# A change to a kernel

A Trainium2 kernel in raw Bass for eight cores. Each change is traced through the code before it is run; then its result is given, and at the end why.

## The inputs

The reference program's inputs, by name, type and shape, before any split over the cores:

~~~text
L0_attn_hidden_states: float32 [4, 4096, 1024]
L0_attn_Wqkv_kernel: float32 [1024, 3072]
L0_attn_Wqkv_bias: float32 [3072]
L0_attn_Wo_kernel: float32 [1024, 1024]
L0_attn_Wo_bias: float32 [1024]
L0_attn_rope_cache: float32 [256, 32, 2]
L0_ffn_W_r: float32 [1024, 1024]
L0_ffn_W_k: float32 [1024, 1024]
L0_ffn_W_v: float32 [1024, 1024]
L0_ffn_mu_r: float32 [1024]
L0_ffn_mu_k: float32 [1024]
~~~

## The kernel

This version passes the check below. Parts that the changes do not touch are left out, as marked.

~~~python
import numpy as np
import ml_dtypes
import concourse.bass as bass
import concourse.mybir as mybir
from concourse.bass_utils import run_bass_kernel_spmd
from contextlib import ExitStack
F32 = mybir.dt.float32
F16 = mybir.dt.float16
BF16 = mybir.dt.bfloat16
AF = mybir.ActivationFunctionType
ALU = mybir.AluOpType
AX = mybir.AxisListType
AP = bass.AP
NH, HD, DM = 16, 64, 1024
NT = 18
FIRST, LAST = 2, 17
GROUPS = {1: [[0, 1], [2, 3, 4, 5], [6, 7, 8, 9], [10, 11, 12, 13], [14, 15, 16, 17]],
          3: [[2, 3], [4, 5, 6, 7], [8, 9, 10, 11], [12, 13, 14, 15], [16, 17]]}
BLOCKS = {1: ["k0", "r0", "k1", "v0", "r1", "v1", "k2", "r2", "v2", "k3", "r3", "v3", "k4", "r4", "v4"],
          3: ["k0", "r0", "v0", "k1", "r1", "v1", "k2", "r2", "v2", "k3", "r3", "v3", "k4", "r4", "v4"]}
# ... lines 21 to 27 stand in the diff
        n, kn = 0, {"k": 0, "r": 0, "v": 0}
        for b in BLOCKS[st]:
            kind, g = b[0], int(b[1:])
            subs = range(8) if kind == "k" else [(i, js) for i in range(len(GROUPS[st][g])) for js in range(2)]
            for s in subs:
                order[st, kind, g, s] = n
                kind_no[st, kind, g, s] = kn[kind]
                n += 1
                kn[kind] += 1
        for kind in "krv":
            kind_no[st, kind, "all"] = kn[kind]
    return order, kind_no
UN, UK = units_of_ffn()
ORDER_KIND = {st: [None] * sum(1 for key in UN if key[0] == st) for st in GROUPS}
for _key, _n in UN.items():
    ORDER_KIND[_key[0]][_n] = (_key[1], UK[_key])
LN_LIST = [(1, t) for t in range(NT)] + [(2, t) for t in range(8)] + [(2, "H")] + [(2, t) for t in range(8, NT)]
LN_LIST += [(3, t) for t in range(FIRST, LAST + 1)]
LN = {key: n for n, key in enumerate(LN_LIST)}
PE_TRANSPOSED = 6
def tp_of(key):
    n = LN[key]
    if n < PE_TRANSPOSED:
        return "tev", n + 1
    return f"tp{n % 2}", 16 * ((n - PE_TRANSPOSED) // 2 + 1)
def slot(ph, t):
    return t % 8 if ph == 1 else (t + 2) % 8
def slot_counts(plan):
    count, at = [0] * 8, {}
    for ph, t in plan:
        count[slot(ph, t)] += 16
        at[ph, t] = count[slot(ph, t)]
    return at
BY_POOL = [(2, t) for t in range(NT)] + [(3, t) for t in range(FIRST, FIRST + 8)]
LD = slot_counts([(1, t) for t in range(NT)] + [(3, t) for t in range(FIRST + 8, LAST + 1)])
LD.update(slot_counts(BY_POOL))
STO = slot_counts([(1, t) for t in range(NT)] + [(3, t) for t in range(FIRST, LAST + 1)])
STO.update(slot_counts([(2, t) for t in range(FIRST, LAST + 1)]))
# ... lines 66 to 70 left out
def units_of_step(t):
# ... lines 72 to 79 left out
    if 1 <= t - 4 <= LAST:
# ... lines 81 to 84 left out
U2, EA, EO = {}, {}, {}
U2_LIST = []
for _t in range(STEPS):
    for _u in units_of_step(_t):
        if _u is not None:
            key = (_t,) + _u
            U2[key] = len(U2_LIST)
            U2_LIST.append(key)
            if _u[0] in "bo":
                EO[key] = len(EO) + 1
            else:
                EA[key] = len(EA) + 1
def kv_slot(t):
# ... lines 98 to 106 stand in the diff
    x0_d = dt("x0", [NT * 128, DM], F32, kind="ExternalInput").ap()
    wqkv_d = dt("wqkv", [DM, 3 * DM], F32, kind="ExternalInput").ap()
    wqkvb_d = dt("wqkvb", [1, 3 * DM], F32, kind="ExternalInput").ap()
    bvt_d = dt("bvt", [128, 8], F32, kind="ExternalInput").ap()
    wo_d = dt("wo", [DM, DM], F32, kind="ExternalInput").ap()
    wob_d = dt("wob", [1, DM], F32, kind="ExternalInput").ap()
    wr_d = dt("wr", [DM, DM], F32, kind="ExternalInput").ap()
    wk_d = dt("wk", [DM, DM], F32, kind="ExternalInput").ap()
    wv_d = dt("wv", [DM, DM], F32, kind="ExternalInput").ap()
    mu_d = dt("mu", [128, 16], F32, kind="ExternalInput").ap()
    cs_d = dt("cs", [128, 2, 3, 64], F32, kind="ExternalInput").ap()
    ident_d = dt("identx", [128, 128], F16, kind="ExternalInput").ap()
    gates_d = dt("gates", [128, 3, 256], BF16, kind="ExternalInput").ap()
    bsel_d = dt("bsel", [128, 1], F32, kind="ExternalInput").ap()
    out_d = dt("out", [16 * 128, DM], F32, kind="ExternalOutput").ap()
    xscr = dt("xscr", [NT * 128, DM], F32).ap()
    nscr = dt("nscr", [NT + 1, 256], F32).ap()
# ... lines 124 to 130 stand in the diff
    gates_sb = sb("gates_sb", [128, 3, 256], BF16)
    mu_sb = sb("mu_sb", [128, 16], F32)
    negmu = sb("negmu", [128, 16], F32)
    bsel_sb = sb("bsel_sb", [128, 1], F32)
    bns = sb("bns", [128, 2, 12], F32)
    mv = sb("mv", [128, 4, 4], F32)
    consts = sb("consts", [128, 2], F32)
    hcol = sb("hcol", [128, 8], F16)
    knq = sb("knq", [128, NT + 1, 2], F32)
    nall = sb("nall", [128, 128, 2], F32)
    kq = sb("kq", [128, NT + 1, 2], F32)
    cb = sb("cb", [128, NT], F32)
    cbt = sb("cbt", [128, 2], F32)
    nrm = sb("nrm", [128, NH], F32)
# ... lines 145 to 162 stand in the diff
    with ExitStack() as s2:
        for n, s, d in ATT_TILES:
            att[n] = s2.enter_context(nc.sbuf_tensor(n, s, d))
    pj = st.enter_context(nc.psum_tensor("pj", [128, 2, 512], F32))
    pv = st.enter_context(nc.psum_tensor("pv", [128, 2, 512], F32))
    sc = st.enter_context(nc.psum_tensor("sc", [128, 2, 1024], F32))
    def bank(st_, n):
        b = (n + (2 if st_ == 3 else 0)) % 8
        if b < 2:
            return pj[:, b, :]
# ... lines 173 to 179 stand in the diff
        names += [f"{n}_{stg}" for n in ("pc", "mxk", "mxr", "mk", "mr", "mv", "ek", "er", "sq", "ev", "rd")]
    names += ["mu", "ea", "eo", "kb", "qb", "rk", "rq", "sqk", "sqq", "one", "kn", "qn", "nw", "nr", "kq", "cb", "zero",
# ... lines 182 to 198 stand in the diff
            s = n % 4
            g.wait_ge(S["stt"], n + 1)
# ... lines 201 to 224 stand in the diff
        for gr in (2, 3, 4):
# ... lines 226 to 237 stand in the diff
            g.wait_ge(S[sto_sem(1, t)], STO[1, t])
            load(2, t)
        for t in range(2):
            rstd(LN[2, t])
# ... lines 242 to 251 stand in the diff
            g.wait_ge(S[sto_sem(1, t)], STO[1, t])
            load(2, t)
        def stabiliser(i):
            a, b, c = window(i)
            g.wait_ge(S["kq"], i + 2)
            step(g.tensor_scalar(cbt[:, 0:1], kq[:, a, 0:1], kq[:, b, 0:1], kq[:, c, 0:1], ALU.max, ALU.max))
            g.wait_ge(S["pl"], own[0])
            step(g.tensor_tensor(cbt[:, 1:2], cbt[:, 0:1], kq[:, i + 1, 1:2], ALU.mult))
            g.wait_ge(S["pl"], own[0])
# ... lines 261 to 271 stand in the diff
            if FIRST <= t - 5 <= LAST:
                j = t - 5
                g.wait_ge(S["eo"], EO[t - 1, "o", 1])
# ... lines 275 to 281 stand in the diff
            if t == 18:
                for u in (2, 3):
                    rstd(LN[3, u])
            if t == 19:
                for u in (4, 5):
                    rstd(LN[3, u])
            if 1 <= t - 2 <= LAST:
# ... lines 289 to 292 left out
            if t >= 15:
                g.wait_ge(S[sto_sem(2, t - 5)], STO[2, t - 5])
                g.wait_ge(S[sto_sem(2, t - 13)], STO[2, t - 13])
                load(3, t - 13)
            if t == 6:
# ... lines 298 to 314 stand in the diff
        g.wait_ge(S[sto_sem(2, 9)], STO[2, 9])
# ... lines 316 to 324 stand in the diff
            src = x0_d if ph == 1 else xscr
            y.dma_start(xtile(ph, t), src[t * 128:(t + 1) * 128, :]).then_inc(S[ld_sem(ph, t)], 16)
        def ffn_transpose(stg, t):
            p = next(i for i, pr in enumerate(PAIRS[stg]) if t in pr[1])
            o = 16 + 128 * PAIRS[stg][p][1].index(t)
            y.wait_ge(S["ap"], LN[stg, t] + 1)
# ... lines 331 to 333 left out
            y.dma_start(lnf[:, p % 2, :, o:o + 128], ln_tm[:, LN[stg, t] % 2, :], transpose=True
                        ).then_inc(S[tp_of((stg, t))[0]], 16)
        def ffn_store(stg, t):
            g = next(i for i, tl in enumerate(GROUPS[stg]) if t in tl)
            y.wait_ge(S[f"rd_{stg}"], UK[stg, "v", g, (GROUPS[stg][g].index(t), 1)] + 1)
            dst = xscr[t * 128:(t + 1) * 128, :] if stg == 1 else out_d[(t - FIRST) * 128:(t - FIRST + 1) * 128, :]
            y.dma_start(dst, xtile(stg, t)).then_inc(S[sto_sem(stg, t)], 16)
# ... lines 341 to 345 left out
        def ffn_sync(stg):
            for g in range(len(GROUPS[stg])):
                for t in GROUPS[stg][g]:
                    ffn_store(stg, t)
                for t in GROUPS[stg][g]:
                    if t + 8 <= LAST:
# ... lines 352 to 355 left out
                if stg == 1 and g == 3:
                    for t in range(2):
                        y.wait_ge(S["ap"], LN[2, t] + 1)
                        if t == 0:
                            y.wait_ge(S["mxr_1"], len(PAIRS[1]))
                        y.dma_start(att["ln2fm"][:, t % 2, :, :], ln_tm[:, LN[2, t] % 2, :], transpose=True
                                    ).then_inc(S[tp_of((2, t))[0]], 16)
        ffn_sync(1)
        for t in range(STEPS):
            if 1 <= t <= NT + 1:
# ... lines 366 to 368 left out
                y.dma_start(nall[:, :, :], AP(nscr.tensor, 256 * (t - 1), [[0, 128], [2, 128], [1, 2]])
                            ).then_inc(S["nr"], 16)
            if t >= 1 and t + 1 < NT:
                y.wait_ge(S["ap"], LN[2, t + 1] + 1)
                y.wait_ge(S["mu"], U2[t - 1, "v", 1] + 1)
                y.dma_start(att["ln2fm"][:, (t + 1) % 2, :, :], ln_tm[:, LN[2, t + 1] % 2, :], transpose=True
                            ).then_inc(S[tp_of((2, t + 1))[0]], 16)
            if 1 <= t - 4 <= LAST:
                i = t - 4
                y.wait_ge(S["nm"], 4 * i)
                if i >= 3:
                    y.wait_ge(S["mu"], U2[i + 2, "o", 1] + 1)
                y.dma_start(att["attnfm"][:, i % 2, :, :], att["attn_tm"][:, i % 2, :], transpose=True
                            ).then_inc(S["ta"], 16)
            if t < NT:
                y.wait_ge(S["rk"], t + 1)
                if t >= 5:
                    y.wait_ge(S["score"], 8 * (t - 4))
                if t == 0:
                    y.wait_ge(S["mu"], 1)
                y.dma_start(att["kT"][:, kv_slot(t), :, :], att["krot"][:, :], transpose=True).then_inc(S["tk"], 16)
            if 1 <= t < NT:
                y.wait_ge(S["rq"], t)
                if t >= 5:
                    y.wait_ge(S["score"], 8 * (t - 4))
                y.dma_start(att["qT"][:, t % 4, :, :], att["qrot"][:, :], transpose=True).then_inc(S["tq"], 16)
            if t <= NT:
                y.wait_ge(S["kn"], min(t + 1, NT))
                if t >= 2:
                    y.wait_ge(S["qn"], t - 1)
                y.dma_start(nscr[t:t + 1, :].rearrange("a (p b) -> (a p) b", b=2), knq[:, t, :]
                            ).then_inc(S["nw"], 16)
            if t == 6:
                y.wait_ge(S["ap"], LN[2, "H"] + 1)
                y.dma_start(att["hfm"][:, :, :], ln_tm[:, LN[2, "H"] % 2, :], transpose=True
                            ).then_inc(S[tp_of((2, "H"))[0]], 16)
            if t in (18, 19):
                for u in ((2, 3) if t == 18 else (4, 5)):
                    if u == 2:
                        y.wait_ge(S["tk"], 16 * NT)
                        y.wait_ge(S["tq"], 16 * (NT - 1))
                        y.wait_ge(S["mu"], U2[LAST, "v", 1] + 1)
                    ffn_transpose(3, u)
        for t in (6, 7):
            ffn_transpose(3, t)
        ffn_sync(3)
        for t in range(LAST - 7, LAST + 1):
            y.wait_ge(S[sto_sem(3, t)], STO[3, t])
    def transposed(a, t):
        p = t // 2
        a.wait_ge(S["tpe"], t + 1)
# ... lines 420 to 422 left out
        a.activation(lnf[:, p % 2, :, 16 + 128 * (t % 2):144 + 128 * (t % 2)],
                     sc[:, t % 2, :].rearrange("p (c n) -> p c n", c=8), AF.Copy).then_inc(S["tev"], 1)
    def ffn_act(a, stg):
        for b in BLOCKS[stg]:
            kind, g = b[0], int(b[1:])
# ... lines 428 to 431 left out
            if stg == 1 and b == "r0":
                for t in range(4, PE_TRANSPOSED):
                    transposed(a, t)
            if kind == "k":
                kf = kfb[g % 2]
                for j in range(8):
# ... lines 438 to 442 left out
                    a.activation(kf[:, j, 0:n], bank(stg, UN[stg, "k", g, j])[:, 0:n], AF.Relu
# ... lines 444 to 449 left out
                a.activation(kf[:, 6:8, 0:n], kf[:, 6:8, 0:n], AF.Square).then_inc(S[f"sq_{stg}"], 1)
            elif kind == "r":
                for i in range(len(GROUPS[stg][g])):
                    for js in range(2):
                        a.wait_ge(S[f"mr_{stg}"], UK[stg, "r", g, (i, js)] + 1)
# ... lines 455 to 461 stand in the diff
            a.dma_start(xtile(1, t), x0_d[t * 128:(t + 1) * 128, :]).then_inc(S[ld_sem(1, t)], 16)
        load(0)
        load(1)
        a.dma_start(ident[:, :], ident_d).then_inc(S["idn"], 16)
        load(2)
        load(3)
        for o, i in ((mu_sb[:, :], mu_d), (bsel_sb[:, :], bsel_d), (gates_sb[:, :, :], gates_d)):
            a.dma_start(o, i).then_inc(S["cst"], 16)
        a.dma_start(t_sb[:, 0, 0:384], cs_d.rearrange("p a b d -> p (a b d)")).then_inc(S["cst"], 16)
# ... lines 471 to 473 left out
        for t in range(STEPS):
            i = t - 3
            for n in range(8):
                if 1 <= i <= LAST:
                    p = 8 * (i - 1) + n
# ... lines 479 to 487 stand in the diff
                u = un[n] if n < len(un) else None
                if u is not None and u[0] in "kqv":
                    name, js = u
                    key = (t, name, js)
                    src = pj[:, U2[key] % 2, :]
                    a.wait_ge(S["mu"], U2[key] + 1)
                    if name == "k":
# ... lines 495 to 497 left out
                        dst = att["k_tm"][:, 512 * js:512 * (js + 1)]
                    elif name == "q":
# ... lines 500 to 502 left out
                        dst = att["q_tm"][:, 512 * js:512 * (js + 1)]
                    else:
                        if t == 0:
                            a.wait_ge(S["zero"], 1)
                        if t >= 5:
                            a.wait_ge(S["pvd"], 8 * (t - 4))
                        dst = AP(att["vaug"], kv_slot(t) * NH * 65 + 65 * 8 * js, [[6 * NH * 65, 128], [65, 8], [1, 64]])
                    a.activation(dst, src, AF.Copy).then_inc(S["ea"], 1)
                if n == 3 and t < NT:
# ... lines 512 to 514 left out
                    a.activation(att["sqn"][:, :], att["k_tm"][:, :], AF.Square).then_inc(S["sqk"], 1)
                if n == 5 and 1 <= t < NT:
                    a.wait_ge(S["qb"], t)
                    a.wait_ge(S["kn"], t + 1)
                    a.activation(att["sqn"][:, :], att["q_tm"][:, :], AF.Square).then_inc(S["sqq"], 1)
# ... lines 520 to 524 left out
    def stats(v, key):
        n = LN[key]
        ph, t = key
        if t == "H":
# ... lines 529 to 537 left out
    def apply(v, key):
        n = LN[key]
        x = xtile(2, 1) if key[1] == "H" else xtile(*key)
        v.wait_ge(S["rs"], n + 1)
        if n >= 2:
            sem, val = tp_of(LN_LIST[n - 2])
            v.wait_ge(S[sem], val)
        v.tensor_scalar(ln_tm[:, n % 2, :], x, mv[:, n % 4, 0:1], mv[:, n % 4, 3:4], ALU.subtract, ALU.mult
                        ).then_inc(S["ap"], 1)
    def mix_delta(v, stg, p):
        g, tl, o = PAIRS[stg][p]
        b = p % 2
        col = AP(lnf, b * 8 * 272 + 15, [[2 * 8 * 272, 128], [272, 8], [1, 1]])
        end = AP(lnf, (1 - b) * 8 * 272 + 271, [[2 * 8 * 272, 128], [272, 8], [1, 1]])
        for t in tl:
            sem, val = tp_of((stg, t))
            v.wait_ge(S[sem], val)
        if stg == 1 and p == 0:
            v.memset(col, 0.0).then_inc(S["pc_1"], 1)
        elif stg == 3 and p == 0:
            v.wait_ge(S["hc"], 1)
            v.tensor_copy(col, AP(hcol, 0, [[8, 128], [1, 8], [1, 1]])).then_inc(S["pc_3"], 1)
        elif tl[0] == FIRST:
            v.wait_ge(S["cst"], 64)
            v.tensor_scalar(col, end, bsel_sb[:, 0:1], None, ALU.mult).then_inc(S[f"pc_{stg}"], 1)
        else:
            v.tensor_copy(col, end).then_inc(S[f"pc_{stg}"], 1)
        v.wait_ge(S[f"pc_{stg}"], p + 1)
        step(v.tensor_tensor(d_fm[:, :, :], lnf[:, b, :, 16:272], lnf[:, b, :, 15:271], ALU.subtract))
# ... lines 567 to 573 stand in the diff
            if g >= 2:
                last = 7 if which == "k" else (len(GROUPS[stg][g - 2]) - 1, 1)
                v.wait_ge(S[f"m{which}_{stg}"], UK[stg, which, g - 2, last] + 1)
        for c in range(lo, hi):
            inst = v.scalar_tensor_tensor(dst[:, c, o:o + 256], d_fm[:, c, :], negmu[:, moff + c:moff + c + 1],
                                          lnf[:, b, c, 16:272], ALU.mult, ALU.add)
        if hi == 8:
            inst.then_inc(S[f"mx{which}_{stg}"], 1)
# ... lines 582 to 590 left out
    def v_block(v, stg, g):
        n = len(GROUPS[stg][g])
        def residual(i, js):
            u = UK[stg, "v", g, (i, js)]
            x = xtile(stg, GROUPS[stg][g][i])[:, 512 * js:512 * (js + 1)]
            v.wait_ge(S[f"ev_{stg}"], u + 1)
            v.scalar_tensor_tensor(x, t_sb[:, u % 2, :], 0.25, x, ALU.mult, ALU.add).then_inc(S[f"rd_{stg}"], 1)
        before = None
        for i in range(n):
            for js in range(2):
                u = UK[stg, "v", g, (i, js)]
                v.wait_ge(S[f"er_{stg}"], UK[stg, "r", g, (i, js)] + 1)
# ... lines 603 to 609 stand in the diff
                    residual(*before)
                before = (i, js)
        residual(*before)
    def ffn_groups(v, stg):
        G = GROUPS[stg]
# ... lines 615 to 624 left out
    def vector_program(v):
# ... lines 626 to 633 left out
        v.wait_ge(S["cst"], 64)
        step(v.tensor_scalar(negmu[:, :], mu_sb[:, :], 1.0, None, ALU.subtract))
        v.tensor_copy(rt[:, 0, :, :], AP(t_sb, 0, [[1024, 128], [64, 3], [1, 64]]))
        v.tensor_scalar(rt[:, 1, :, 0:32], AP(t_sb, 192, [[1024, 128], [64, 3], [1, 32]]), -1.0, None, ALU.mult)
        step(v.tensor_copy(rt[:, 1, :, 32:64], AP(t_sb, 224, [[1024, 128], [64, 3], [1, 32]])))
# ... lines 639 to 642 left out
        ffn_groups(v, 1)
        v.wait_ge(S["mr_1"], UK[1, "r", "all"])
        v.wait_ge(S["mk_1"], UK[1, "k", "all"])
        v.memset(att["bo16"][:, :], 0.0)
        v.memset(AP(att["vaug"], 64, [[6 * NH * 65, 128], [65, 6 * NH], [1, 1]]), 1.0).then_inc(S["zero"], 1)
# ... lines 648 to 654 stand in the diff
        def norm(i, r):
            q = 4 * (i - 1) + r
            src = lambda off, w: AP(pv, (q % 2) * 512 + off, [[1024, 128], [65, 4], [1, w]])
            v.wait_ge(S["pvd"], 8 * (i - 1) + 2 * r + 2)
            step(v.tensor_scalar(zs[:, 0, :], src(64, 1), 1e-30, None, ALU.max))
# ... lines 660 to 664 left out
            v.tensor_tensor(AP(att["attn_tm"], (i % 2) * DM + 256 * r, [[2 * DM, 128], [64, 4], [1, 64]]), src(0, 64),
                            AP(zs, 4, [[8, 128], [1, 4], [0, 64]]), ALU.mult).then_inc(S["nm"], 1)
        heads = lambda tl, off: AP(tl, off, [[DM, 128], [128, 8], [64, 2], [1, 64]])
        swapped = lambda tl: AP(tl, 32, [[DM, 128], [64, 16], [-32, 2], [1, 32]])
        halves = lambda tl: AP(tl, 0, [[DM, 128], [64, 16], [32, 2], [1, 32]])
        def rope_products(t, src):
            par = 2 if t == 1 else t % 2
            step(v.tensor_tensor(heads(att["t1"], 0), heads(src, 0),
                                 AP(rt, par * 64, [[384, 128], [0, 8], [0, 2], [1, 64]]), ALU.mult))
            step(v.tensor_tensor(halves(att["t2"]), swapped(src),
                                 AP(rt, 192 + par * 64, [[384, 128], [0, 16], [32, 2], [1, 32]]), ALU.mult))
        def k_bias(t):
            v.wait_ge(S["ea"], EA[t, "k", 1])
            if t == 0:
                v.wait_ge(S["gb"], 16)
            v.tensor_tensor(att["k_tm"][:, :], att["k_tm"][:, :], att["bqk"][:, DM:2 * DM], ALU.add
                            ).then_inc(S["kb"], 1)
        def k_rope_a(t):
            v.wait_ge(S["kb"], t + 1)
            rope_products(t, att["k_tm"])
        def k_rope_b(t):
# ... lines 686 to 688 left out
            v.tensor_tensor(att["krot"][:, :], att["t1"][:, :], att["t2"][:, :], ALU.add).then_inc(S["rk"], 1)
        def q_bias(t):
            v.wait_ge(S["ea"], EA[t, "q", 1])
            v.tensor_tensor(att["q_tm"][:, :], att["q_tm"][:, :], att["bqk"][:, 0:DM], ALU.add
                            ).then_inc(S["qb"], 1)
        def q_rope_a(t):
            v.wait_ge(S["qb"], t)
            rope_products(t, att["q_tm"])
        def q_rope_b(t):
# ... lines 698 to 700 left out
            v.tensor_tensor(att["qrot"][:, :], att["t1"][:, :], att["t2"][:, :], ALU.add).then_inc(S["rq"], 1)
        def max_norm(src, dst, sem, ready, val):
            v.wait_ge(S[ready], val)
            step(v.tensor_reduce(nrm[:, :], src[:, :].rearrange("p (h d) -> p h d", h=NH), AX.X, ALU.add))
            v.wait_ge(S["dve"], own[0])
            v.tensor_reduce(dst, nrm[:, :], AX.X, ALU.max).then_inc(S[sem], 1)
        def spread_norms(t):
            v.wait_ge(S["nr"], 16 * (t + 1))
            v.tensor_reduce(kq[:, t, :], nall[:, :, :].rearrange("p k b -> p b k"), AX.X, ALU.max
                            ).then_inc(S["kq"], 1)
        def out_half(t, js):
            h = slice(512 * js, 512 * (js + 1))
# ... lines 713 to 719 stand in the diff
                v.wait_ge(S["mu"], U2[t, "o", js] + 1)
                v.tensor_tensor(x, pj[:, U2[t, "o", js] % 2, :], x, ALU.add).then_inc(S["eo"], 1)
        def attended(i):
# ... lines 723 to 729 stand in the diff
                norm(i - 1, 2)
            if t >= 1 and t + 1 < NT:
                stats(v, (2, t + 1))
            if attended(i):
                gate(i, 1)
# ... lines 735 to 765 left out
            if t < NT:
                max_norm(att["sqn"], knq[:, t, 0:1], "kn", "sqk", t + 1)
# ... lines 768 to 781 left out
                mix_delta(v, 3, 1)
            if attended(i):
                gate(i, 6)
                norm(i, 1)
            if 1 <= t < NT:
# ... lines 787 to 797 stand in the diff
            if t == 7:
                sem, val = tp_of((2, "H"))
                v.wait_ge(S[sem], val)
# ... lines 801 to 807 stand in the diff
        mix(v, 3, 2)
        ffn_groups(v, 3)
    def transpose(t, i):
        t.wait_ge(S["ap"], i + 1)
        if i == 0:
            t.wait_ge(S["idn"], 16)
        if i >= 2:
            t.wait_ge(S["tev"], i - 1)
        for c in range(8):
            last = t.matmul(sc[:, i % 2, 128 * c:128 * (c + 1)], ln_tm[:, i % 2, 128 * c:128 * (c + 1)], ident[:, :],
# ... lines 818 to 829 stand in the diff
                    transpose(t, i)
            if stg == 1 and b == "r0":
                t.wait_ge(S["ek_1"], 8)
                for i in range(4, PE_TRANSPOSED):
                    transpose(t, i)
            for s in subs:
                u = UN[stg, kind, g, s]
                first = s in (0, (0, 0))
                if kind == "k" and first:
                    t.wait_ge(S[f"mxk_{stg}"], PAIRS_TO[stg][g])
                if kind == "r" and first:
                    t.wait_ge(S[f"mxr_{stg}"], PAIRS_TO[stg][g])
                if kind == "v" and first:
                    t.wait_ge(S[f"sq_{stg}"], 4 * (g + 1))
                if g == 0 and stg == 1 and kind == "k" and s in (0, 4):
                    t.wait_ge(S["wk0" if s == 0 else "wk1"], 16)
                if g == 0 and stg == 1 and kind == "r" and s in ((0, 0), (0, 1)):
# ... lines 847 to 854 stand in the diff
                    t.wait_ge(S["tev"], PE_TRANSPOSED)
                if u >= 8:
                    kind8, no8 = ORDER_KIND[stg][u - 8]
                    t.wait_ge(S[f"e{kind8}_{stg}"], no8 + 1)
                elif stg == 3:
                    t.wait_ge(S["exp"], 8 * LAST)
                    t.wait_ge(S["nm"], 4 * LAST)
                    if u >= 6:
                        t.wait_ge(S["eo"], EO[21, "o", u - 6])
# ... lines 864 to 876 stand in the diff
        ffn_pe(t, 1)
        def scores(i, n):
            p = 8 * (i - 1) + n
            if n == 0:
                t.wait_ge(S["tk"], 16 * min(i + 2, NT))
# ... lines 882 to 884 left out
            for ci, w in enumerate(window(i)):
                for e in range(2):
                    h = slice(64 * e, 64 * e + 64)
                    last = t.matmul(sc[:, p % 2, 512 * e + 128 * ci:512 * e + 128 * (ci + 1)],
                                    att["kT"][h, kv_slot(w), n, :], att["qT"][h, i % 4, n, :], start=True, stop=True)
            last.then_inc(S["score"], 1)
        def values(i, n):
# ... lines 892 to 894 left out
            if n == 0:
                t.wait_ge(S["ea"], EA[min(i + 1, LAST), "v", 1])
            if n % 2 == 0 and q >= 2:
                t.wait_ge(S["nm"], q - 1)
            for e in range(2):
# ... lines 900 to 906 stand in the diff
        def unit(s, name, js):
# ... lines 908 to 914 stand in the diff
                sem, val = tp_of((2, s))
                t.wait_ge(S[sem], val)
            if name == "b" and js == 0:
                t.wait_ge(S["wo"], 128)
                t.wait_ge(S["gc"], 32)
            if name == "o" and js == 0:
# ... lines 921 to 925 left out
            elif U2_LIST[u - 2][1] in "bo":
                t.wait_ge(S["eo"], EO[U2_LIST[u - 2]])
            else:
                t.wait_ge(S["ea"], EA[U2_LIST[u - 2]])
            ps = pj[:, u % 2, :]
# ... lines 931 to 946 stand in the diff
            un = units_of_step(s)
            for n in range(8):
                if 1 <= s - 3 <= LAST:
                    scores(s - 3, n)
                if n < len(un) and un[n] is not None:
                    unit(s, *un[n])
                p = 8 * (s - 4) + n - 2
                if 0 <= p < 8 * LAST:
# ... lines 955 to 974 left out
def host_prep(inputs):
# ... lines 976 to 978 left out
    wo = np.ascontiguousarray(inputs["L0_attn_Wo_kernel"], dtype=np.float32)
# ... lines 980 to 983 left out
    wv = np.ascontiguousarray(inputs["L0_ffn_W_v"], dtype=np.float32).T.copy()
# ... lines 985 to 992 left out
    mu = np.concatenate([mu_r.reshape(8, 128).T, mu_k.reshape(8, 128).T], axis=1).copy()
# ... lines 994 to 999 left out
    first = np.concatenate([np.zeros_like(gA), gC], axis=1)
    last = np.concatenate([gA, np.zeros_like(gC)], axis=1)
    in_maps = []
    for core in range(8):
        b, h = core // 2, core % 2
        xs = np.zeros((NT * 128, DM), np.float32)
# ... lines 1006 to 1011 left out
        g1 = first if h == 0 else interior
        g2 = interior if h == 0 else last
# ... lines 1014 to 1018 left out
        in_maps.append(dict(
            x0=xs, wqkv=wqkv_p, wqkvb=wqkvb_p, bvt=bvt, wo=wo, wob=wob[None, :].copy(),
            wr=wr, wk=wk, wv=wv, mu=mu, cs=cs, identx=np.eye(128, dtype=np.float16), gates=np.ascontiguousarray(gates), bsel=bsel))
    return in_maps
_NC_CACHE = None
def kernel(**inputs):
# ... lines 1025 to 1029 left out
    out = np.empty((4, 4096, DM), np.float32)
# ... lines 1031 to 1034 left out
~~~

## The check

Each version is built for the chip and then run in the instruction-level simulator with its race detector on. The run must end, and the outputs must be finite and agree with the reference within bounds. A version can fail by a data race, a semaphore race, a deadlock, NaN or inf, wrong values, a read of memory that it has not written, or a refusal by the build. The simulator fills memory that was never written with NaN and refuses most reads of bytes that still belong to an earlier tile. The race detector takes semaphore waits and drains, with what follows from them, as order. Queue order serves between TensorE's matmuls and transposes, except in the row-tile case below; on another engine it does not order a compute instruction's write after an earlier compute instruction's read, whatever the distance. It also counts as data races, when nothing orders them, two engines on one PSUM bank and 32-partition quadrant, reads included; two matmuls from different row tiles of one tiling mode into one bank and quadrant; and two Pool instructions in which different Q7 cores both read or both write the same 16 partitions, the cores being counted from each operand's start partition. A wait on an engine's compute instruction covers its earlier compute instructions. Most reads of SBUF or PSUM bytes last written under another tensor's name are refused, padding included.

## Change 1, to the kernel above

~~~diff
--- before.py
+++ after.py
@@ -21,7 +21,6 @@
 PAIRS = {st: [(g, tl[2 * i:2 * i + 2], 256 * i) for g, tl in enumerate(GROUPS[st]) for i in range(len(tl) // 2)]
          for st in GROUPS}
 PAIRS_TO = {st: [sum(1 for p in PAIRS[st] if p[0] <= g) for g in range(len(GROUPS[st]))] for st in GROUPS}
-XPAR = {1: 0, 3: 1}
 def units_of_ffn():
     order, kind_no = {}, {}
     for st in GROUPS:
@@ -98,9 +97,6 @@
     return 5 if t == 1 else t % 5
 def window(i):
     return [0, 1, 2] if i == 1 else [i - 1, i, i + 1 if i < LAST else 1]
-SLOT_R, SLOT_K, SLOT_V, SLOT_Q2, SLOT_K2 = 0, 1, 2, 3, 4
-SLOT_V2, SLOT_O2 = SLOT_K, SLOT_R
-SLOTS = {1: dict(k=SLOT_K, r=SLOT_R, v=SLOT_V), 3: dict(k=SLOT_K2, r=SLOT_Q2, v=SLOT_V)}
 def build_nc():
     nc = bass.Bass("TRN2", target_bir_lowering=False)
     dt = nc.dram_tensor
@@ -124,7 +120,19 @@
     st = ExitStack()
     sb = lambda n, s, d: st.enter_context(nc.sbuf_tensor(n, s, d))
     xs_sb = sb("xs_sb", [128, 8, DM], F32)
-    w_sb = sb("w_sb", [128, 5, 8, DM], F16)
+    wk_sb = sb("wk_sb", [128, 8, DM], F16)
+    wr_sb = sb("wr_sb", [128, 8, DM], F16)
+    wv_sb = sb("wv_sb", [128, 8, DM], F16)
+    def shared(name, others):
+        with ExitStack() as s0:
+            tiles = [s0.enter_context(nc.sbuf_tensor(*o)) for o in others]
+        return [sb(name, [128, 8, DM], F16)] + tiles
+    wo_sb, th1 = shared("wo_sb", [("th1", [128, 4, DM], F32)])
+    wq_sb, th3 = shared("wq_sb", [("th3", [128, 4, DM], F32)])
+    wka_sb, xk30, xr30 = shared("wka_sb", [("xk30", [128, 8, 512], F16), ("xr30", [128, 8, 512], F16)])
+    wva_sb, xk31, xr31 = shared("wva_sb", [("xk31", [128, 8, 512], F16), ("xr31", [128, 8, 512], F16)])
+    FFN_W = dict(k=wk_sb, r=wr_sb, v=wv_sb)
+    ATT_W = dict(q=wq_sb, k=wka_sb, v=wva_sb, o=wo_sb)
     ln_tm = sb("ln_tm", [128, 2, DM], F16)
     ident = sb("ident", [128, 128], F16)
     row0 = sb("row0", [128, 128], F16)
@@ -145,18 +153,18 @@
     zs = sb("zs", [128, 2, 4], F32)
     rt = sb("rt", [128, 2, 3, 64], F16)
     ffn, att = {}, {}
-    FFN_TILES = [("lnf", [128, 2, 8, 272], F16), ("d_fm", [128, 8, 256], F16),
-                 ("xk1", [128, 8, 512], F16), ("xr1", [128, 8, 512], F16),
-                 ("kf1", [128, 8, 512], F16), ("xk0", [128, 8, 512], F16), ("xr0", [128, 8, 512], F16),
-                 ("kf0", [128, 8, 512], F16), ("th", [128, 4, DM], F32), ("t_sb", [128, 2, 512], F32)]
+    FFN_TILES = [("lnf", [128, 2, 8, 272], F16), ("d_fm", [128, 8, 256], F16), ("t_sb", [128, 2, 512], F32),
+                 ("kf0", [128, 8, 512], F16), ("kf1", [128, 8, 512], F16),
+                 ("xk0", [128, 8, 512], F16), ("xr0", [128, 8, 512], F16),
+                 ("xk1", [128, 8, 512], F16), ("xr1", [128, 8, 512], F16)]
     ATT_TILES = [("ln2fm", [128, 2, 8, 128], F16), ("k_tm", [128, DM], F16), ("q_tm", [128, DM], F16),
-                 ("krot", [128, DM], F16), ("qrot", [128, DM], F16), ("padB", [128, DM], F16), ("t1", [128, DM], F16),
+                 ("krot", [128, DM], F16), ("qrot", [128, DM], F16), ("t1", [128, DM], F16),
                  ("t2", [128, DM], F16), ("sqn", [128, DM], BF16),
-                 ("bqk", [128, 2 * DM], F16), ("hfm", [128, 8, 128], F16), ("padA", [128, 1280], F16),
+                 ("bqk", [128, 2 * DM], F16), ("hfm", [128, 8, 128], F16),
                  ("kT", [128, 6, 8, 128], F16), ("vaug", [128, 6, NH * 65], F16),
-                 ("qT", [128, 4, 8, 128], F16), ("padC", [128, 4096], F16), ("probs", [128, 4, 768], BF16),
+                 ("qT", [128, 4, 8, 128], F16), ("probs", [128, 3, 768], BF16),
                  ("attn_tm", [128, 2, DM], F16), ("attnfm", [128, 2, 8, 128], F16),
-                 ("bo_in", [1, DM], F16), ("bvt_sb", [128, 8], F16), ("bo16", [128, DM], F16)]
+                 ("bvt_sb", [128, 8], F16), ("bo16", [128, DM], F16)]
     with ExitStack() as s1:
         for n, s, d in FFN_TILES:
             ffn[n] = s1.enter_context(nc.sbuf_tensor(n, s, d))
@@ -173,7 +181,7 @@
         if b < 4:
             return pv[:, b - 2, :]
         return sc[:, (b - 4) // 2, 512 * (b % 2):512 * (b % 2) + 512]
-    names = ["cst", "idn", "wk0", "wk1", "wr0", "wr1", "wv", "wq", "wka", "wva", "wo", "w3k", "w3r", "gb", "gc", "tpe", "tev",
+    names = ["cst", "idn", "wk0", "wk1", "wr0", "wr1", "wv", "wq", "wka", "wva", "wo", "gb", "gc", "tpe", "tev",
              "tp0", "tp1", "stt", "rs", "ap", "dve", "pl", "pre", "hc"]
     names += [f"{n}{i}" for n in ("ld", "sto", "ldg", "stg") for i in range(8)]
     for stg in (1, 3):
@@ -182,17 +190,19 @@
               "tk", "tq", "ta", "score", "exp", "gate", "pvd", "nm"]
     S = {n: st.enter_context(nc.semaphore(n)) for n in names}
     xtile = lambda ph, t: xs_sb[:, slot(ph, t), :]
-    xkb = [ffn["xk0"], ffn["xk1"]]
-    xrb = [ffn["xr0"], ffn["xr1"]]
+    xkb = {1: [ffn["xk0"], ffn["xk1"]], 3: [xk30, xk31]}
+    xrb = {1: [ffn["xr0"], ffn["xr1"]], 3: [xr30, xr31]}
+    thb = {1: th1, 3: th3}
     kfb = [ffn["kf0"], ffn["kf1"]]
-    lnf, d_fm, th, t_sb = ffn["lnf"], ffn["d_fm"], ffn["th"], ffn["t_sb"]
+    lnf, d_fm, t_sb = ffn["lnf"], ffn["d_fm"], ffn["t_sb"]
+    bo_in = att["hfm"][0:1, :, :].rearrange("p c n -> p (c n)")
     def gpsimd_program(g):
         own = [0]
         def step(inst):
             own[0] += 1
             return inst.then_inc(S["pl"], 1)
-        def weights(sl, src, cols, sem, lo=0, n=DM):
-            g.dma_start(w_sb[:, sl, :, lo:lo + n],
+        def weights(dst, src, cols, sem, lo=0, n=DM):
+            g.dma_start(dst[:, :, lo:lo + n],
                         AP(src.tensor, cols + lo, [[src.shape[1], 128], [128 * src.shape[1], 8], [1, n]])
                         ).then_inc(S[sem], 16)
         def rstd(n):
@@ -201,24 +211,24 @@
             step(g.tensor_scalar(mv[:, s, 2:3], mv[:, s, 1:2], 1e-5, None, ALU.add))
             g.wait_ge(S["pl"], own[0])
             g.tensor_tensor(mv[:, s, 3:4], mv[:, s, 2:3], consts[:, 0:1], ALU.pow).then_inc(S["rs"], 1)
-        def chunk(sl, src, cols, c, sem):
-            g.dma_start(w_sb[:, sl, c, :], AP(src.tensor, c * 128 * src.shape[1] + cols, [[src.shape[1], 128], [1, DM]])
+        def chunk(dst, src, cols, c, sem):
+            g.dma_start(dst[:, c, :], AP(src.tensor, c * 128 * src.shape[1] + cols, [[src.shape[1], 128], [1, DM]])
                         ).then_inc(S[sem], 16)
         def load(ph, t):
             src = xscr[t * 128:(t + 1) * 128, :]
             g.dma_start(xtile(ph, t), src).then_inc(S[ld_sem(ph, t)], 16)
         g.wait_ge(S["ld0"], 16)
         g.wait_ge(S["ld1"], 16)
-        weights(SLOT_K, wk_d, 0, "wk0", 0, 512)
+        weights(wk_sb, wk_d, 0, "wk0", 0, 512)
         g.wait_ge(S["pre"], 1)
         for n in range(2):
             rstd(n)
-        weights(SLOT_K, wk_d, 0, "wk1", 512, 512)
-        weights(SLOT_R, wr_d, 0, "wr0", 0, 512)
-        weights(SLOT_R, wr_d, 0, "wr1", 512, 512)
+        weights(wk_sb, wk_d, 0, "wk1", 512, 512)
+        weights(wr_sb, wr_d, 0, "wr0", 0, 512)
+        weights(wr_sb, wr_d, 0, "wr1", 512, 512)
         for n in range(2, 4):
             rstd(n)
-        weights(SLOT_V, wv_d, 0, "wv")
+        weights(wv_sb, wv_d, 0, "wv")
         for n in range(4, 6):
             rstd(n)
         done = 0
@@ -226,12 +236,14 @@
             for t in GROUPS[1][gr]:
                 rstd(LN[1, t])
             g.wait_ge(S["pc_1"], PAIRS_TO[1][gr])
-            upto = {2: 5, 3: 10, 4: 16}[gr]
+            upto = {2: 8, 3: 16, 4: 24}[gr]
             for c in range(done, upto):
                 if c < 8:
-                    chunk(SLOT_K2, wqkv_d, DM, c, "wka")
+                    chunk(wka_sb, wqkv_d, DM, c, "wka")
+                elif c < 16:
+                    chunk(wva_sb, wqkv_d, 2 * DM, c - 8, "wva")
                 else:
-                    chunk(SLOT_Q2, wqkv_d, 0, c - 8, "wq")
+                    chunk(wq_sb, wqkv_d, 0, c - 16, "wq")
             done = upto
         for t in range(4):
             g.wait_ge(S[sto_sem(1, t + 10)], STO[1, t + 10])
@@ -242,10 +254,9 @@
         g.wait_ge(S["mxr_1"], len(PAIRS[1]))
         g.dma_start(att["bqk"][:, :], AP(wqkvb_d.tensor, 0, [[0, 128], [1, 2 * DM]])).then_inc(S["gb"], 16)
         g.wait_ge(S["mk_1"], UK[1, "k", "all"])
-        weights(SLOT_V2, wqkv_d, 2 * DM, "wva")
         g.wait_ge(S["mr_1"], UK[1, "r", "all"])
         g.wait_ge(S["rd_1"], UK[1, "v", "all"])
-        g.dma_start(att["bo_in"][:, :], wob_d).then_inc(S["gc"], 16)
+        g.dma_start(bo_in, wob_d).then_inc(S["gc"], 16)
         g.dma_start(att["bvt_sb"][:, :], bvt_d).then_inc(S["gc"], 16)
         for t in range(4, 8):
             g.wait_ge(S[sto_sem(1, t + 10)], STO[1, t + 10])
@@ -261,11 +272,6 @@
             step(g.tensor_tensor(cbt[:, 0:1], cbt[:, 1:2], consts[:, 1:2], ALU.pow))
             g.wait_ge(S["pl"], own[0])
             g.tensor_scalar(cb[:, i:i + 1], cbt[:, 0:1], -0.125, None, ALU.mult).then_inc(S["cb"], 1)
-        def w3_chunk(c):
-            if c < 8:
-                chunk(SLOT_K2, wk_d, 0, c, "w3k")
-            else:
-                chunk(SLOT_Q2, wr_d, 0, c - 8, "w3r")
         for t in range(STEPS):
             if t >= 1 and t + 1 < NT:
                 rstd(LN[2, t + 1])
@@ -275,7 +281,7 @@
                 g.dma_start(xscr[j * 128:(j + 1) * 128, :], xtile(2, j)).then_inc(S[sto_sem(2, j)], 16)
             if t < 4:
                 for c in (2 * t, 2 * t + 1):
-                    chunk(SLOT_O2, wo_d, 0, c, "wo")
+                    chunk(wo_sb, wo_d, 0, c, "wo")
             if t == 4:
                 g.wait_ge(S["ap"], LN[2, 0] + 1)
                 load(2, 8)
@@ -298,17 +304,6 @@
                 rstd(LN[2, "H"])
                 g.wait_ge(S["ap"], LN[2, "H"] + 1)
                 load(2, 9)
-            if t == LAST:
-                g.wait_ge(S["mu"], U2[LAST, "q", 1] + 1)
-                for c in range(2):
-                    w3_chunk(c)
-            if t in (18, 19, 20):
-                for m in range(4):
-                    g.wait_ge(S["score"], 8 * (t - 4) + 2 * m + 2)
-                    w3_chunk(2 + 4 * (t - 18) + m)
-            if t == 21:
-                for c in (14, 15):
-                    w3_chunk(c)
         g.wait_ge(S["eo"], EO[21, "o", 1])
         g.dma_start(xscr[LAST * 128:(LAST + 1) * 128, :], xtile(2, LAST)).then_inc(S[sto_sem(2, LAST)], 16)
         g.wait_ge(S[sto_sem(2, LAST)], STO[2, LAST])
@@ -316,9 +311,9 @@
         load(3, 9)
         for u in range(6, LAST + 1):
             rstd(LN[3, u])
-        for sn in ("wk0", "wk1", "wr0", "wr1", "wv", "wva"):
+        for sn in ("wk0", "wk1", "wr0", "wr1", "wv"):
             g.wait_ge(S[sn], 16)
-        for sn in ("wq", "wka", "wo", "w3k", "w3r"):
+        for sn in ("wq", "wka", "wva", "wo"):
             g.wait_ge(S[sn], 128)
     def sync_program(y):
         def load(ph, t):
@@ -455,7 +450,7 @@
                         if g >= 1 and i == 0 and js == 0:
                             m = len(GROUPS[stg][g - 1]) - 1
                             a.wait_ge(S[f"ev_{stg}"], UK[stg, "v", g - 1, (m, 1)] + 1)
-                        a.activation(th[:, i, 512 * js:512 * (js + 1)], bank(stg, UN[stg, "r", g, (i, js)]),
+                        a.activation(thb[stg][:, i, 512 * js:512 * (js + 1)], bank(stg, UN[stg, "r", g, (i, js)]),
                                      AF.Tanh, scale=0.5).then_inc(S[f"er_{stg}"], 1)
     def scalar_program(a):
         def load(t):
@@ -479,9 +474,9 @@
                     a.wait_ge(S["score"], p + 1)
                     if n == 0:
                         a.wait_ge(S["cb"], i)
-                    if p >= 4:
-                        a.wait_ge(S["pvd"], p - 3)
-                    a.activation(att["probs"][:, p % 4, :].rearrange("p (e k) -> p e k", e=2),
+                    if p >= 3:
+                        a.wait_ge(S["pvd"], p - 2)
+                    a.activation(att["probs"][:, p % 3, :].rearrange("p (e k) -> p e k", e=2),
                                  AP(sc, (p % 2) * 1024, [[2048, 128], [512, 2], [1, 384]]), AF.Exp,
                                  bias=cb[:, i:i + 1], scale=0.125).then_inc(S["exp"], 1)
                 un = units_of_step(t)
@@ -567,7 +562,7 @@
     def mix_part(v, stg, p, which, lo, hi):
         g, tl, o = PAIRS[stg][p]
         b = p % 2
-        dst = (xkb if which == "k" else xrb)[(g + XPAR[stg]) % 2]
+        dst = (xkb if which == "k" else xrb)[stg][g % 2]
         moff = 8 if which == "k" else 0
         if lo == 0:
             v.wait_ge(S["dve"], own[0])
@@ -603,7 +598,7 @@
                 v.wait_ge(S[f"mv_{stg}"], u + 1)
                 if u >= 2:
                     v.wait_ge(S[f"rd_{stg}"], u - 1)
-                v.scalar_tensor_tensor(t_sb[:, u % 2, :], th[:, i, 512 * js:512 * (js + 1)], 1.0,
+                v.scalar_tensor_tensor(t_sb[:, u % 2, :], thb[stg][:, i, 512 * js:512 * (js + 1)], 1.0,
                                        bank(stg, UN[stg, "v", g, (i, js)]), ALU.add, ALU.mult
                                        ).then_inc(S[f"ev_{stg}"], 1)
                 if before is not None:
@@ -648,7 +643,7 @@
         def gate(i, n):
             p = 8 * (i - 1) + n
             gi = 1 if i == FIRST else (2 if i == LAST else 0)
-            edge = AP(att["probs"], (p % 4) * 768, [[4 * 768, 128], [256, 2], [384, 2], [1, 128]])
+            edge = AP(att["probs"], (p % 3) * 768, [[3 * 768, 128], [256, 2], [384, 2], [1, 128]])
             msk = AP(gates_sb, gi * 256, [[768, 128], [128, 2], [0, 2], [1, 128]])
             v.wait_ge(S["exp"], p + 1)
             v.tensor_tensor(edge, edge, msk, ALU.mult).then_inc(S["gate"], 1)
@@ -713,7 +708,7 @@
             if t == 4:
                 v.wait_ge(S["gc"], 32)
                 v.wait_ge(S["mu"], U2[t, "b", js] + 1)
-                v.tensor_tensor(att["bo16"][0:1, h], pj[0:1, U2[t, "b", js] % 2, :], att["bo_in"][:, h], ALU.add
+                v.tensor_tensor(att["bo16"][0:1, h], pj[0:1, U2[t, "b", js] % 2, :], bo_in[:, h], ALU.add
                                 ).then_inc(S["eo"], 1)
             elif 1 <= t - 4 <= LAST:
                 x = xtile(2, t - 4)[:, h]
@@ -723,7 +718,6 @@
             return 1 <= i <= LAST
         for t in range(STEPS):
             i = t - 3
-            out_half(t - 1, 1)
             if attended(i):
                 gate(i, 0)
             if attended(i - 1):
@@ -787,11 +781,12 @@
                 q_rope_b(t)
             if t == 19:
                 mix_part(v, 3, 0, "k", 4, 8)
+            out_half(t, 0)
             if attended(i):
                 gate(i, 7)
             if 1 <= t < NT:
                 max_norm(att["sqn"], knq[:, t + 1, 1:2], "qn", "sqq", t)
-            out_half(t, 0)
+            out_half(t, 1)
             if t == 6:
                 stats(v, (2, "H"))
                 apply(v, (2, "H"))
@@ -801,7 +796,6 @@
                 v.tensor_scalar(AP(hcol, 0, [[8, 128], [1, 8], [1, 1]]),
                                 AP(att["hfm"], 127, [[8 * 128, 128], [128, 8], [1, 1]]),
                                 bsel_sb[:, 0:1], None, ALU.mult).then_inc(S["hc"], 1)
-        out_half(21, 1)
         mix_part(v, 3, 1, "k", 0, 8)
         norm_pair(v, 3, 6, 7)
         mix_part(v, 3, 1, "r", 0, 8)
@@ -818,12 +812,10 @@
                             start=True, stop=True)
         last.then_inc(S["tpe"], 1)
     def ffn_pe(t, stg):
-        W = SLOTS[stg]
         for b in BLOCKS[stg]:
             kind, g = b[0], int(b[1:])
             tl = GROUPS[stg][g]
             n = 128 * len(tl)
-            xp = (g + XPAR[stg]) % 2
             subs = range(8) if kind == "k" else [(i, js) for i in range(len(tl)) for js in range(2)]
             if stg == 1 and b == "k0":
                 for i in range(4):
@@ -847,8 +839,6 @@
                     t.wait_ge(S["wr0" if s == (0, 0) else "wr1"], 16)
                 if g == 0 and stg == 1 and kind == "v" and first:
                     t.wait_ge(S["wv"], 16)
-                if g == 0 and stg == 3 and kind in "kr" and first:
-                    t.wait_ge(S["w3k" if kind == "k" else "w3r"], 128)
                 if stg == 1 and 4 <= u < 8:
                     t.wait_ge(S["tev"], 4)
                 if stg == 1 and 12 <= u < 16:
@@ -864,13 +854,13 @@
                 ps = bank(stg, u)
                 for c in range(8):
                     if kind == "k":
-                        last = t.matmul(ps[:, 0:n], w_sb[:, W["k"], c, 128 * s:128 * (s + 1)], xkb[xp][:, c, 0:n],
+                        last = t.matmul(ps[:, 0:n], wk_sb[:, c, 128 * s:128 * (s + 1)], xkb[stg][g % 2][:, c, 0:n],
                                         start=(c == 0), stop=(c == 7))
                     else:
                         i, js = s
-                        src = xrb[xp] if kind == "r" else kfb[g % 2]
+                        src = xrb[stg][g % 2] if kind == "r" else kfb[g % 2]
                         last = t.matmul(ps, src[:, c, 128 * i:128 * (i + 1)],
-                                        w_sb[:, W[kind], c, 512 * js:512 * (js + 1)],
+                                        FFN_W[kind][:, c, 512 * js:512 * (js + 1)],
                                         start=(c == 0), stop=(c == 7))
                 last.then_inc(S[f"m{kind}_{stg}"], 1)
     def tensor_program(t):
@@ -900,7 +890,7 @@
                 h = 2 * n + e
                 for ci, w in enumerate(window(i)):
                     last = t.matmul(pv[:, q % 2, 65 * (h % 4):65 * (h % 4) + 65],
-                                    att["probs"][:, p % 4, 384 * e + 128 * ci:384 * e + 128 * (ci + 1)],
+                                    att["probs"][:, p % 3, 384 * e + 128 * ci:384 * e + 128 * (ci + 1)],
                                     att["vaug"][:, kv_slot(w), 65 * h:65 * h + 65],
                                     start=(ci == 0), stop=(ci == 2))
             last.then_inc(S["pvd"], 1)
@@ -908,7 +898,7 @@
             key = (s, name, js)
             u = U2[key]
             if s == 0 and js == 0:
-                t.wait_ge(S["wka" if name == "k" else "wva"], 128 if name == "k" else 16)
+                t.wait_ge(S["wka" if name == "k" else "wva"], 128)
             if s == 1 and name == "q" and js == 0:
                 t.wait_ge(S["wq"], 128)
             if name == "k" and js == 0:
@@ -931,16 +921,15 @@
             for c in range(8):
                 cols = slice(512 * js, 512 * (js + 1))
                 if name == "b":
-                    last = t.matmul(ps[0:1, :], att["bvt_sb"][:, c:c + 1], w_sb[:, SLOT_O2, c, cols],
+                    last = t.matmul(ps[0:1, :], att["bvt_sb"][:, c:c + 1], wo_sb[:, c, cols],
                                     start=(c == 0), stop=(c == 7))
                 elif name == "o":
                     if c == 0:
                         t.matmul(ps, row0[:, :], att["bo16"][:, cols], start=True, stop=False)
-                    last = t.matmul(ps, att["attnfm"][:, (s - 4) % 2, c, :], w_sb[:, SLOT_O2, c, cols],
+                    last = t.matmul(ps, att["attnfm"][:, (s - 4) % 2, c, :], wo_sb[:, c, cols],
                                     start=False, stop=(c == 7))
                 else:
-                    sl = {"k": SLOT_K2, "q": SLOT_Q2, "v": SLOT_V2}[name]
-                    last = t.matmul(ps, att["ln2fm"][:, s % 2, c, :], w_sb[:, sl, c, cols],
+                    last = t.matmul(ps, att["ln2fm"][:, s % 2, c, :], ATT_W[name][:, c, cols],
                                     start=(c == 0), stop=(c == 7))
             last.then_inc(S["mu"], 1)
         for s in range(STEPS):
~~~

### Trace

Step 1. The hunks, in order.
- `XPAR`, `SLOT_*` and `SLOTS` go.
- `w_sb` (five slots) becomes seven `[128, 8, DM]` F16 tensors. `shared` overlays `th1` on `wo_sb`, `th3` on `wq_sb`, `xk30`/`xr30` on `wka_sb`, and `xk31`/`xr31` on `wva_sb`.
- `FFN_TILES` loses `th` and is reordered. `ATT_TILES` loses the three pads and `bo_in`; `probs` goes from 4 slots to 3.
- Semaphores `w3k` and `w3r` go. `xkb`, `xrb` and `thb` are chosen by stage. `bo_in` becomes a view of `hfm` row 0.
- Pool: destinations become tensors; `upto` becomes 8/16/24; `wva` comes in chunks (128); the `w3_chunk` reloads go.
- Scalar: tanh writes `thb[stg]`; the probs ring is `p % 3` with `pvd` at `p - 2`.
- Vector: `dst`, the `thb` read and the gate stride change; both `out_half` calls sit at the end of a step.
- Tensor: operands are renamed, the `w3k`/`w3r` waits go, and the `wva` wait is 128.

Step 2. Space, persistent part, in bytes per partition. `xs_sb` is 8 × 1024 × 4 = 32768. Each weight tensor is 8 × 1024 × 2 = 16384, and seven make 114688. Together that is 147456. `ln_tm` is 4096, `ident` and `row0` 512, `gates_sb` 1536, `mu_sb` and `negmu` 128, `bsel_sb` 4, `bns` 96, `mv` 64, `consts` 8, `hcol` 16, `knq` 152, `nall` 1024, `kq` 152, `cb` 72, `cbt` 8, `nrm` 64, `zs` 32, `rt` 768. Those add to 8732. The persistent total is 156188 before any rounding.

Step 3. Space, overlaid part. The `s1` stack closes before `s2` opens, so only the larger list counts.
- FFN: `lnf` 8704, `d_fm` 4096, `t_sb` 4096, `kf0`/`kf1` 16384, four x buffers 32768; sum 66048.
- ATT: `ln2fm` 4096, seven `[128, DM]` 2-byte tiles 14336, `bqk` 4096, `hfm` 2048, `kT` 12288, `vaug` 12480, `qT` 8192, `probs` 3 × 768 × 2 = 4608, `attn_tm` 4096, `attnfm` 4096, `bvt_sb` 16, `bo16` 2048; sum 72400.

The peak is 156188 + 72400 = 228588 bytes.

Step 4. The same sum for the passing code. The weights were 5 × 16384 = 81920, so the persistent part was 123420. ATT also held `padB` 2048, `padA` 2560, `padC` 8192, `bo_in` 2048 and a fourth `probs` slot of 1536, together 16384, which gives 88784. FFN with `th` was 82432 and stayed smaller. The old peak was 212204. The change adds 32768 and removes 16384, so growth is exactly 16384.

Step 5. Against which limit? The Trainium skill's SBUF page gives 224 KiB active per partition, 229376 bytes, less 16 KiB for the DMA descriptor ring, leaving about 208 KiB, 212992 bytes. The old peak sits 788 bytes below 212992. The new peak is 15596 bytes above it, though 788 bytes below the raw 229376. The scratch is in use here, because `g.dma_start` on Pool is a software-generated DMA. `bass.Bass("TRN2", target_bir_lowering=False)` names no other scratch size. Does `shared` recover anything more? Its inner stack returns the space of `th1` and the others before `sb(name, ...)` takes it, so each pair is already counted once. No printed line returns the weight tensors, since all are entered on `st`. The allocation of the last ATT tiles therefore goes past the usable end.

Step 6. Overlay names, in case the space exists. `th1` is read by `scalar_tensor_tensor` in stage 1 after tanh writes it under the same name. `wo_sb` chunks are first issued at step 0, after `g.wait_ge(S["rd_1"], UK[1, "v", "all"])`; those residuals follow every `th1` read on Vector, so that closes. `th3` is written after `mr_3`, and those matmuls sit behind the last `q` unit on TensorE, so no `wq_sb` read is left.

Step 7. `xk30` and `xk31` replace `wka_sb` and `wva_sb`. When can `mix_part(v, 3, 0, ...)` begin? It follows `mix_delta`, which waits for the transposes of tiles 2 and 3. The first of those is behind `y.wait_ge(S["mu"], U2[LAST, "v", 1] + 1)`. This covers the last value projection and, provided the k unit precedes v in `units_of_step` (lines partly left out), the last key projection.

Step 8. Weight counts. `done` runs 0 to 8 for `wka`, 8 to 16 for `wva`, 16 to 24 for `wq`. Each gets eight increments of 16, which is 128, and unit and tail waits ask for 128. The new targets are memory used by nothing earlier, so the removed late `weights(SLOT_V2, ...)` leaves no hazard. Stage 3 reads `wk_sb` and `wr_sb`, written once in stage 1 and waited for there by TensorE; removing the `w3k` waits leaves nothing unwritten.

Step 9. The probs ring. Exp of p = 3 writes slot 0 and waits `pvd` ≥ 1, so values(0) is done. At a middle p = 67 the slot is 1 and the wait is 65, the end of values(64), also slot 1. At the last p = 135 it is 133, the end of values(132), slot 0 for both. Can it block? TensorE issues values two positions behind scores, so values(p − 3) precedes values(p − 2), which follows scores(p). No cycle appears. The gate stride `3 * 768` matches the tensor's row.

Step 10. `bo_in` in `hfm`. The DMA writes 1024 F16 into partition 0 and Vector reads them at t = 4 after `gc` ≥ 32. The halo transpose at t = 6 waits `ap` for "H", which Vector issues after both of those adds, so their completion is covered. The name is `hfm` throughout.

Step 11. `out_half(t, 1)` now runs in step t rather than at the top of t + 1. Does TensorE need a later Vector result before o,1? The values up to n = 5 of step t use gates issued earlier in Vector's list; gate 7 also comes before this call, and its values matmul is at n = 1 of the next step. No wait back to the next step is visible; the exact unit positions are left out.

Step 12. Weighing. No race, wrong name or cycle was found on the printed lines. The space total is the one fault, and it comes at construction, before any instruction could run. 228588 bytes against 212992 is a gap no rounding closes. The doubt left is whether the allocator really holds back the 16 KiB; the new layout fits the raw 224 KiB narrowly. The forecast is that the build runs out of SBUF while placing the attention tiles.

Verdict before the run: the build refuses it (chance of passing: 22 in 100).

### Result

The version was refused by the build.

~~~text
AssertionError: ran out of SBUF while allocating tensor xk1 (dt.float16[128, 8, 512]); need 8192B, have 6848B (base=222496, top=229344)
  line 1017, in kernel: _NC_CACHE = build_nc()
  line 170, in build_nc: ffn[n] = s1.enter_context(nc.sbuf_tensor(n, s, d))
~~~

## Trying a fix

Steps 2 to 5 found it: with seven weight tensors even `xk1` (8192B) misses 6848B, and ATT needs 15904 more. Overlaying `wq` on `wr_sb` frees 16384, so `wr` needs reloading. Also, `bqk` would overwrite live `kf0` of group 4; swapping `kf0` and `kf1` cures that.

~~~diff
--- before.py
+++ after.py
@@ -129,9 +129,8 @@
         return [sb(name, [128, 8, DM], F16)] + tiles
     wo_sb, th1 = shared("wo_sb", [("th1", [128, 4, DM], F32)])
-    wq_sb, th3 = shared("wq_sb", [("th3", [128, 4, DM], F32)])
     wka_sb, xk30, xr30 = shared("wka_sb", [("xk30", [128, 8, 512], F16), ("xr30", [128, 8, 512], F16)])
     wva_sb, xk31, xr31 = shared("wva_sb", [("xk31", [128, 8, 512], F16), ("xr31", [128, 8, 512], F16)])
     FFN_W = dict(k=wk_sb, r=wr_sb, v=wv_sb)
-    ATT_W = dict(q=wq_sb, k=wka_sb, v=wva_sb, o=wo_sb)
+    ATT_W = dict(q=wr_sb, k=wka_sb, v=wva_sb, o=wo_sb)
     ln_tm = sb("ln_tm", [128, 2, DM], F16)
     ident = sb("ident", [128, 128], F16)
@@ -155,5 +154,5 @@
     ffn, att = {}, {}
     FFN_TILES = [("lnf", [128, 2, 8, 272], F16), ("d_fm", [128, 8, 256], F16), ("t_sb", [128, 2, 512], F32),
-                 ("kf0", [128, 8, 512], F16), ("kf1", [128, 8, 512], F16),
+                 ("kf1", [128, 8, 512], F16), ("kf0", [128, 8, 512], F16),
                  ("xk0", [128, 8, 512], F16), ("xr0", [128, 8, 512], F16),
                  ("xk1", [128, 8, 512], F16), ("xr1", [128, 8, 512], F16)]
@@ -182,5 +181,5 @@
             return pv[:, b - 2, :]
         return sc[:, (b - 4) // 2, 512 * (b % 2):512 * (b % 2) + 512]
-    names = ["cst", "idn", "wk0", "wk1", "wr0", "wr1", "wv", "wq", "wka", "wva", "wo", "gb", "gc", "tpe", "tev",
+    names = ["cst", "idn", "wk0", "wk1", "wr0", "wr1", "wv", "wq", "wka", "wva", "wo", "w3r", "gb", "gc", "tpe", "tev",
              "tp0", "tp1", "stt", "rs", "ap", "dve", "pl", "pre", "hc"]
     names += [f"{n}{i}" for n in ("ld", "sto", "ldg", "stg") for i in range(8)]
@@ -193,5 +192,5 @@
     xkb = {1: [ffn["xk0"], ffn["xk1"]], 3: [xk30, xk31]}
     xrb = {1: [ffn["xr0"], ffn["xr1"]], 3: [xr30, xr31]}
-    thb = {1: th1, 3: th3}
+    thb = {1: th1, 3: th1}
     kfb = [ffn["kf0"], ffn["kf1"]]
     lnf, d_fm, t_sb = ffn["lnf"], ffn["d_fm"], ffn["t_sb"]
@@ -237,12 +236,10 @@
                 rstd(LN[1, t])
             g.wait_ge(S["pc_1"], PAIRS_TO[1][gr])
-            upto = {2: 8, 3: 16, 4: 24}[gr]
+            upto = {2: 5, 3: 10, 4: 16}[gr]
             for c in range(done, upto):
                 if c < 8:
                     chunk(wka_sb, wqkv_d, DM, c, "wka")
-                elif c < 16:
+                else:
                     chunk(wva_sb, wqkv_d, 2 * DM, c - 8, "wva")
-                else:
-                    chunk(wq_sb, wqkv_d, 0, c - 16, "wq")
             done = upto
         for t in range(4):
@@ -256,4 +253,6 @@
         g.wait_ge(S["mk_1"], UK[1, "k", "all"])
         g.wait_ge(S["mr_1"], UK[1, "r", "all"])
+        for c in range(8):
+            chunk(wr_sb, wqkv_d, 0, c, "wq")
         g.wait_ge(S["rd_1"], UK[1, "v", "all"])
         g.dma_start(bo_in, wob_d).then_inc(S["gc"], 16)
@@ -305,4 +304,8 @@
                 g.wait_ge(S["ap"], LN[2, "H"] + 1)
                 load(2, 9)
+            if t == LAST:
+                g.wait_ge(S["mu"], U2[LAST, "q", 1] + 1)
+                for c in range(8):
+                    chunk(wr_sb, wr_d, 0, c, "w3r")
         g.wait_ge(S["eo"], EO[21, "o", 1])
         g.dma_start(xscr[LAST * 128:(LAST + 1) * 128, :], xtile(2, LAST)).then_inc(S[sto_sem(2, LAST)], 16)
@@ -314,5 +317,5 @@
         for sn in ("wk0", "wk1", "wr0", "wr1", "wv"):
             g.wait_ge(S[sn], 16)
-        for sn in ("wq", "wka", "wva", "wo"):
+        for sn in ("wq", "wka", "wva", "wo", "w3r"):
             g.wait_ge(S[sn], 128)
     def sync_program(y):
@@ -838,4 +841,6 @@
                 if g == 0 and stg == 1 and kind == "r" and s in ((0, 0), (0, 1)):
                     t.wait_ge(S["wr0" if s == (0, 0) else "wr1"], 16)
+                if g == 0 and stg == 3 and kind == "r" and first:
+                    t.wait_ge(S["w3r"], 128)
                 if g == 0 and stg == 1 and kind == "v" and first:
                     t.wait_ge(S["wv"], 16)
~~~

Six weight tensors bring the ATT peak to 228864 against 229344. `wq` waits for all of `mr_1`, the reload for the last q unit, and stage 3 waits for `w3r` at 128; tanh in stage 3 follows the last `wo_sb` read. With the swap `bqk` lies on `kf1`, whose group 3 the store waits have closed. The risk left is another overlap or a cycle through the three probs slots and the moved `out_half`, since unit positions are not printed. Chance of passing: 77 in 100.

The patched version passed the check.

The pass confirms that the six-tensor layout fits and that the changed order holds together. Whether `bqk` raced before the swap was not run alone, nor was the patched version run on a chip. In the cause, "misses 6848B" is wrong: 6848B was what remained, so `xk1` was 1344 short. The patch removes both the overflow and the overlap of `bqk` with `kf0`, but gives up resident `wr`, the separate `wq_sb` and `th3`, and the early `wq` load.

## Why change 1 failed

Per partition, the persistent tensors plus the list being placed must fit what the descriptor scratch leaves, as the SBUF page gives it. Before the change, five slots with stage 3 reloads kept both lists inside.

A DMA into an overlaid tile must also be ordered after the last reads of its bytes. `bqk` then lay at 20480 to 24576, over `xk1` and `xr1`, which the store of tile 13 closes.

On a chip. The build refuses this version, so no program exists and nothing reaches a chip.

The trace in hindsight. The forecast was right. Step 5 decided it, by setting the sum against 224 KiB less the scratch.

Step 5 is false in "The allocation of the last ATT tiles therefore goes past the usable end", and step 12 in "while placing the attention tiles". The FFN list comes first and already overflows: 156188 + 66048 = 222236 against about 212,800, so ATT is never reached. Step 3's "only the larger list counts" gives the peak, but not which tile is refused.

Step 5's limit of 212992 is about 160 too high, 32 of it by the message's top; the margin of 788 becomes about 630 before padding.

Step 12 is also unsupported in "The space total is the one fault". In the reordered lists `bqk` takes bytes 18432 to 22528 of the overlay and `kf0` takes 16896 to 25088. Pool issues the `bqk` load after `mxr_1` and the store of tile 13, and no printed wait before it is shown to cover group 4's reads of `kf0` in `v4`. The two `rstd` calls before it wait for `stats` of the first two stage 2 tiles, and the lines that place those `stats` in Vector's list are left out, so the race is likely rather than proved. The trace did not compare these offsets, and the build stopped before any race could show (not run). In the patched version `kf1`, last read in group 3, takes those bytes.

Step 12's doubt is likely settled: the base is 16644 above the tensors' sum, which fits the 16 KiB held back plus 260 bytes, likely padding in part. Steps 7 and 11 rested partly on left-out lines, `units_of_step` among them.

To carry over. When a change turns reused weight slots into separate persistent tensors, add the descriptor scratch to the SBUF sum and total each overlaid list in allocation order, since the first one over the limit is refused. When it reorders overlaid lists, compare the byte ranges again with the wait in front of each early load or other write.
